# A change to a kernel

A Trainium2 kernel in raw Bass. Each change is traced through the code before it is run; then its result is given, and at the end why.

## The inputs

The reference program's inputs, by name, type and shape:

~~~text
L0_attn_x: float32 [8, 512, 128]
L0_attn_ln1_g: float32 [128]
L0_attn_ln1_b: float32 [128]
L0_attn_Wq: float32 [128, 1024]
L0_attn_Wk: float32 [128, 1024]
L0_attn_Wv: float32 [128, 1024]
L0_attn_Wo: float32 [1024, 128]
L0_attn_ln2_g: float32 [128]
L0_attn_ln2_b: float32 [128]
L0_attn_Wf1: float32 [128, 512]
L0_attn_Wf2: float32 [512, 128]
L0_ffn_gate_w: float32 [128, 8]
L0_ffn_gate_b: float32 [8]
L0_ffn_w1: float32 [8, 128, 512]
L0_ffn_b1: float32 [8, 512]
L0_ffn_w2: float32 [8, 512, 128]
L0_ffn_b2: float32 [8, 128]
~~~

## The kernel

This version passes the check below. Parts that the changes do not touch are left out, as marked.

~~~python
from contextlib import ExitStack
import concourse.bass as bass
from concourse import mybir
F32 = mybir.dt.float32
F32R = mybir.dt.float32r
BF16 = mybir.dt.bfloat16
U32 = mybir.dt.uint32
I32 = mybir.dt.int32
ALU = mybir.AluOpType
ACT = mybir.ActivationFunctionType
AX = mybir.AxisListType
P = 128
B, T, D = 8, 512, 128
# ... lines 14 to 17 left out
NF = 4
F = NF * P
E = 8
# ... lines 21 to 43 stand in the diff
        def sb(name, shape, dt=F32):
            return ctx.enter_context(nc.sbuf_tensor(name, shape, dt))
        def sem(name):
            return ctx.enter_context(nc.semaphore(name))
        wq = [sb(f"wq_{k}", [P, H * DH], F32R) for k in ("hi", "lo")]
        wk = [sb(f"wk_{k}", [P, H * DH], F32R) for k in ("hi", "lo")]
        wv = [sb(f"wv_{k}", [P, H * DH], F32R) for k in ("hi", "lo")]
        wo = [sb(f"wo_{k}", [P, PAIRS * D], F32R) for k in ("hi", "lo")]
        wf1 = [sb(f"wf1_{k}", [P, F], F32R) for k in ("hi", "lo")]
# ... lines 53 to 59 stand in the diff
        causal = sb("causal", [P, P])
        before = sb("before", [P, P], BF16)
# ... lines 62 to 69 left out
        hT = [[sb(f"hT{n}_{k}", [P, T], F32R) for k in ("hi", "lo")] for n in range(2)]
        h2T = [sb(f"h2T_{k}", [P, T], F32R) for k in ("hi", "lo")]
        gT = [sb(f"gT_{k}", [P, NF, T], F32R) for k in ("hi", "lo")]
        oT = [sb(f"oT_{k}", [P, T], F32R) for k in ("hi", "lo")]
# ... lines 74 to 76 left out
        spot = [0]
        def take(n, back=None):
            if back is not None:
                spot[0] = back
            a = spot[0]
            spot[0] += n
            return work[:, a:a + n]
# ... lines 84 to 90 left out
        on = chunks(take(T))
        e_q, e_k = take(T), take(T)
        xln = chunks(take(T))
# ... lines 94 to 117 stand in the diff
        assert spot[0] <= WORK * T
        z = [v_aug[:, n * 2 * T:(n + 1) * 2 * T].rearrange("p (c k d) -> p c k d", c=CH, k=2) for n in range(ZBUF)]
# ... lines 120 to 126 stand in the diff
        rstd = [sb(f"rstd{n}", [P, CH]) for n in range(3)]
        den = sb("den", [P, 2 * CH])
# ... lines 129 to 131 left out
        pe_ = sb("gate_exp", [P, CH, E])
# ... lines 133 to 137 left out
        base = sb("base", [P, E])
# ... lines 139 to 143 left out
        cnt = sb("cnt", [P, E])
        early = sb("early", [P, E + 1])
        low_c = sb("low_c", [P, E])
        high_c = sb("high_c", [P, E])
# ... lines 148 to 162 stand in the diff
            return ctx.enter_context(nc.psum_tensor(name, [P, n * 512], F32))
        bkA, bkB, bkC = (ps(n, 1)[:, :] for n in ("bank_q", "bank_k", "bank_u"))
# ... lines 165 to 167 left out
        bkE, bkF = sc_banks[:, 0:512], sc_banks[:, 512:1024]
        bkG, bkH = o_banks[:, 0:512], o_banks[:, 512:1024]
        bank = [bkA, bkB, bkC, bkE, bkF, bkG, bkH, bkY]
        ld_stage = [sem(f"ld_stage{n}") for n in range(2)]
        ld_wq, ld_wk, ld_wvo, ld_small, ld_w2_b1, ld_b2 = (
            sem(n) for n in ("ld_wq", "ld_wk", "ld_wvo", "ld_small", "ld_w2_b1", "ld_b2"))
        ld_xln, ld_xres = sem("ld_xln"), sem("ld_xres")
        cst, cst_dve, whi, wlo, w1hi, w1lo = (sem(n) for n in ("cst", "cst_dve", "whi", "wlo", "w1hi", "w1lo"))
# ... lines 176 to 181 left out
        ln_st, ln_mv, ln_ve, ln_r, ln_x = ([sem(f"{a}{n}") for n in range(3)]
                                           for a in ("ln_st", "ln_mv", "ln_ve", "ln_r", "ln_x"))
        f1_mm, yt_mm, h2_mm, ff1_mm, ff2_mm, y2_mm, x3_mm, gate_mm, rank_mm = (
            sem(n) for n in ("f1_mm", "yt_mm", "h2_mm", "ff1_mm", "ff2_mm", "y2_mm", "x3_mm", "gate_mm", "rank_mm"))
        h32_sb, h_hi, h_lo, x1_sb, xx_sb, h232_sb, h2_hi, h2_lo, gelu_sb, g_hi, g_lo = (
            sem(n) for n in ("h32_sb", "h_hi", "h_lo", "x1_sb", "xx_sb", "h232_sb", "h2_hi", "h2_lo", "gelu_sb",
                             "g_hi", "g_lo"))
        y2_sb, s3_sb, x3T_sb, lg_sb, lg_st, ex_sb, tp, rk, cnt_sb, rt_sb, dup_sb, x3_st, sct = (
            sem(n) for n in ("y2_sb", "s3_sb", "x3T_sb", "lg_sb", "lg_st", "ex_sb", "tp", "rk", "cnt_sb", "rt_sb", "dup_sb",
                             "x3_st", "sct"))
# ... lines 192 to 200 stand in the diff
            sem(n) for n in ("z_sum", "c_sb", "c_st", "c_mv", "c_ve", "c_r", "c_nm", "c_out"))
        out_st = [sem(f"out_st{n}") for n in range(2)]
# ... lines 203 to 210 stand in the diff
            eng.wait_ge(nh_set, 1)
        block = ctx.enter_context(nc.Block())
        @block.sync
        def _(sp):
            sp.dma_start(xln, x_of(0)).then_inc(ld_xln, 16)
            sp.dma_start(v_aug[:, 0:1024], wq_d).then_inc(ld_wq, 16)
            sp.dma_start(v_aug[:, 1024:2048], wk_d).then_inc(ld_wk, 16)
            sp.dma_start(stage[:, 0, :], wf1_d).then_inc(ld_stage[0], 16)
# ... lines 219 to 234 left out
            def store_x3(b):
                sp.wait_ge(ln_x[2], b + 1)
                sp.dma_start(x3_d[bass.ds(b * T, T), :].rearrange("(c p) d -> p c d", p=P),
                             routed[:, :, 0, 0:D]).then_inc(x3_st, 16)
            load_xln(1)
            sp.dma_start(xres, x_of(0)).then_inc(ld_xres, 16)
            sp.wait_ge(wlo, 6)
            for e in range(2):
# ... lines 243 to 282 stand in the diff
                sp.dma_start(z[i % ZBUF], res_d[i * 2 * T:(i + 1) * 2 * T, :].rearrange(
                    "(c p k) d -> p c k d", p=P, k=2)).then_inc(ld_z[i % ZBUF], 16)
            def store_group(i):
                sp.wait_ge(c_out, (i + 1) * CH)
                sp.dma_start(out_d[i].rearrange("(c p) d -> p c d", p=P), oc[i % 2]).then_inc(out_st[i % 2], 16)
# ... lines 288 to 295 left out
        def _(pe):
            def split3(out, w, wcols, m, mcols, first=True, last=True):
                pe.matmul(out, w[0][:, wcols], m[0][:, mcols], start=first, stop=False)
                pe.matmul(out, w[1][:, wcols], m[0][:, mcols], start=False, stop=False)
                return pe.matmul(out, w[0][:, wcols], m[1][:, mcols], start=False, stop=last)
            def blk(c, n=P):
                return slice(c * n, (c + 1) * n)
            ALLT = slice(0, T)
            def turn(out, src):
                for c in range(CH):
                    mm = pe.transpose(out[:, blk(c)], src(c), ident[:, :])
# ... lines 307 to 328 left out
            def y_t(b, out):
                pe.wait_ge(yT_sb, b + 1)
                turn(out, lambda c: colT[:, blk(c)]).then_inc(yt_mm, 1)
            def h2_t(b, out):
                pe.wait_ge(ln_x[1], b + 1)
                turn(out, lambda c: x1[:, c, :]).then_inc(h2_mm, 1)
            def ffn1(b, f, out):
                if f == 0:
                    pe.wait_ge(h2_lo, b + 1)
                split3(out[:, :], wf1, blk(f), h2T, ALLT).then_inc(ff1_mm, 1)
            def ffn2(b, out):
# ... lines 340 to 344 left out
            def y2_t(b, out):
                pe.wait_ge(y2_sb, b + 1)
                turn(out, lambda c: colT[:, blk(c)]).then_inc(y2_mm, 1)
# ... lines 348 to 479 left out
            pe.wait_ge(cst, CST_ALL)
# ... lines 481 to 486 left out
            for c in range(CH):
                v_proj(0, 0, c, (bkC, bkE, bkF, bkG)[c])
            pe.wait_ge(v_sb, CH)
# ... lines 490 to 549 stand in the diff
            columns(g_last)
# ... lines 551 to 591 stand in the diff
                return act.activation(out, src, ACT.Copy)
            def y_copy(b):
                act.wait_ge(wo_mm, PAIRS * (b + 1))
                copy(colT, bkY[:, :]).then_inc(yT_sb, 1)
            def front_scale(b, reuse):
# ... lines 597 to 599 left out
                act.activation(h32, bkB[:, :], ACT.Identity, bias=cols[:, 1:2], scale=cols[:, 0:1]).then_inc(h32_sb, 1)
# ... lines 601 to 609 left out
            def gelus(b, fs, banks):
                for f in fs:
                    act.wait_ge(ff1_mm, b * NF + f + 1)
                    act.activation(g32[f], banks[f][:, :], ACT.Gelu).then_inc(gelu_sb, 1)
            def g_high(b, fs):
                for f in fs:
                    act.wait_ge(gelu_sb, b * NF + f + 1)
                    copy(gT[0][:, f, :], g32[f]).then_inc(g_hi, 1)
            def y2_copy(b, src):
                act.wait_ge(ff2_mm, b + 1)
                copy(colT, src[:, :]).then_inc(y2_sb, 1)
            def x3_copy(b, src):
                act.wait_ge(x3_mm, b + 1)
                copy(colT, src[:, :]).then_inc(x3T_sb, 1)
            def gate_exp(b):
                act.wait_ge(lg_st, 2 * (b + 1))
                act.activation(pe_[:, :, :], lg[:, :, :], ACT.Exp).then_inc(ex_sb, 1)
# ... lines 627 to 700 left out
            for n, w in enumerate((wf1, wf2)):
                act.wait_ge(ld_stage[n], 16)
                copy(w[0][:, :], stage[:, n, :]).then_inc(whi, 1)
# ... lines 704 to 706 left out
            for c in range(CH):
                v_copy(c + 1, 0, c, (bkC, bkE, bkF, bkG)[c])
# ... lines 709 to 763 stand in the diff
                    act.wait_ge(out_st[n], i0 * 8)
                for c in range(CH):
                    act.activation(oc[n][:, c, :], sc[n][:, c, :], ACT.Identity, bias=nmr[n][:, c:c + 1],
                                   scale=rs_c[n][:, c:c + 1]).then_inc(c_out, 1)
# ... lines 768 to 773 left out
        def _(dve):
            def f32(ap):
                return ap.bitcast(F32)
            def low(out, whole, high):
                return dve.tensor_tensor(out, whole, f32(high), ALU.subtract)
            def ln_stats(k, src, i):
                for c in range(CH):
                    ins = dve.bn_stats(stats[k][:, c, :], src[:, c, :])
# ... lines 782 to 784 left out
                for c in range(CH):
                    ins = dve.bn_aggr(mv[k][:, c, :], stats[k][:, c, :])
                ins.then_inc(ln_mv[k], 1)
            def ln_apply(k, out, src, i):
                dve.wait_ge(ln_r[k], i + 1)
                for c in range(CH):
                    ins = dve.tensor_scalar(out(c), src[:, c, :], mv[k][:, c, 0:1], rstd[k][:, c:c + 1],
# ... lines 792 to 804 left out
            def residual1(b, src):
                dve.wait_ge(yt_mm, b + 1)
                dve.wait_ge(ld_xres, 16 * (b + 1))
                dve.tensor_tensor(x1, bank_chunks(src), xres, ALU.add).then_inc(x1_sb, 1)
            def stats1(b):
                dve.wait_ge(x1_sb, b + 1)
                ln_stats(1, x1, b)
            def norm2(b):
                dve.wait_ge(xx_sb, b + 1)
                ln_apply(1, lambda c: x1[:, c, :], x1, b)
            def low2(b):
                dve.wait_ge(h2_hi, b + 1)
                dve.wait_ge(h232_sb, b + 1)
                low(h2T[1][:, :], h232, h2T[0][:, :]).then_inc(h2_lo, 1)
            def residual2(b, src):
                dve.wait_ge(y2_mm, b + 1)
                dve.tensor_tensor(xx1, bank_chunks(src), xx1, ALU.add).then_inc(s3_sb, 1)
            def stats2(b):
                dve.wait_ge(s3_sb, b + 1)
                ln_stats(2, xx1, b)
            def norm3(b):
                ln_apply(2, lambda c: routed[:, c, 0, 0:D], xx1, b)
# ... lines 827 to 965 left out
            def then(ins):
                planned[0] += 1
# ... lines 968 to 975 stand in the diff
                then(dve.tensor_tensor(lt, ntc[:, :].unsqueeze(1).broadcast_to(eb),
                                       tidx[:, 0:n].unsqueeze(2).broadcast_to(eb), ALU.is_le))
                then(dve.tensor_reduce(en[:, 0:n], lt, AX.X, ALU.add))
                then(dve.tensor_tensor(lt, lt, weight.unsqueeze(1).broadcast_to(eb), ALU.mult))
            def rows_of(at, n):
                lt = le[:, 0:n, :]
# ... lines 982 to 997 stand in the diff
                rows_of(0, EARLY)
# ... lines 999 to 1003 left out
            def plan_counts():
# ... lines 1005 to 1007 left out
                then(dve.tensor_tensor(nt[:, :], nt[:, :], early[:, 0:E], ALU.subtract))
# ... lines 1009 to 1018 stand in the diff
            dve.memset(neg_half[:, :], -0.5).then_inc(nh_set, 1)
# ... lines 1020 to 1022 left out
            for n, w in enumerate((wq, wk)):
                dve.wait_ge(whi, n + 1)
                low(w[1][:, :], v_aug[:, n * 1024:(n + 1) * 1024], w[0][:, :]).then_inc(wlo, 1)
                if n == 0:
                    front_low(0, 0)
            dve.wait_ge(cst, CST_ALL)
            dve.tensor_scalar(base[:, :], iota_e[:, :], float(REGION), None, ALU.mult)
            for n, w in ((2, wv), (3, wo)):
                dve.wait_ge(whi, n + 1)
                low(w[1][:, :], v_aug[:, n * 1024:(n + 1) * 1024], w[0][:, :]).then_inc(wlo, 1)
            dve.wait_ge(wlo, 4)
            dve.memset(va[:, :, :, DH:DV1], 1.0).then_inc(cst_dve, 1)
            q_phis(0, 0)
            k_phis(0, 0)
# ... lines 1037 to 1104 stand in the diff
                dve.wait_ge(z_sum, i + 1)
                x3_of = chunks(x3_all[:, bass.ds(i * T, T)])
                dve.tensor_tensor(sc[k], x3_of, zs[k], ALU.add).then_inc(c_sb, 1)
                dve.wait_ge(c_sb, i + 1)
                for c in range(CH):
                    ins = dve.bn_stats(stats[k][:, c, :], sc[k][:, c, :])
                ins.then_inc(c_st, 1)
                apart(dve)
                dve.wait_ge(c_st, i + 1)
                for c in range(CH):
                    ins = dve.bn_aggr(mv[k][:, c, :], stats[k][:, c, :])
# ... lines 1116 to 1125 left out
        def _(pool):
            def count(v):
                return v if isinstance(v, int) else pool.snap(pool.to_reg(v))
            def rstds(k, i):
                nth = count(i + 1)
# ... lines 1131 to 1136 left out
            def twice(b):
                nth = count(b + 1)
                apart(pool)
                pool.wait_ge(x1_sb, nth)
                pool.tensor_tensor(xx1, x1, xres, ALU.add).then_inc(xx_sb, 1)
            def duplicate(b):
                nth = count(b + 1)
                apart(pool)
                pool.wait_ge(ln_x[2], nth)
                pool.tensor_copy(routed[:, :, 1, 0:D], routed[:, :, 0, 0:D]).then_inc(dup_sb, 1)
            def g_low(b, fs):
                for f in fs:
                    pool.wait_ge(g_hi, b * NF + f + 1)
                    pool.tensor_tensor(gT[1][:, f, :], g32[f], gT[0][:, f, :].bitcast(F32), ALU.subtract
                                       ).then_inc(g_lo, 1)
            def scatter_chunk(b, c):
# ... lines 1153 to 1164 left out
            def then(ins, wait=True):
                n[0] += 1
                ins.then_inc(cst, 1)
                if wait:
                    pool.wait_ge(cst, n[0])
# ... lines 1170 to 1177 left out
            then(pool.affine_select(out=before[:, :], in_=ones_b[:, :], compare_op=ALU.is_gt, fill=0.0, base=0,
                                    pattern=[[1, P]], channel_multiplier=-1), False)
# ... lines 1180 to 1200 stand in the diff
                        scatter_chunk(b - 2, c)
                if b > 0:
# ... lines 1203 to 1209 left out
                if b > 0:
                    routed_free(b - 1)
                    rstds(2, b - 1)
# ... lines 1213 to 1242 stand in the diff
                    pool.wait_ge(c_sb, i - 1)
                zg = z[i % ZBUF]
                pool.tensor_tensor(zs[i % 2], zg[:, :, 0, :], zg[:, :, 1, :], ALU.add).then_inc(z_sum, 1)
            def rs(i, k):
                pool.wait_ge(c_nm, i + 1)
                pool.tensor_scalar(ve[k][:, :], mv[k][:, :, 1], EPS_LN, 1.0, ALU.add, ALU.mult).then_inc(c_ve, 1)
# ... lines 1249 to 1251 left out
                pool.tensor_tensor(nmr[k][:, :], nmr[k][:, :], rs_c[k][:, :], ALU.mult).then_inc(c_r, 1)
# ... lines 1253 to 1274 left out
~~~

## The check

Each version is built for the chip and then run in the instruction-level simulator with its race detector on. The run must end, and the outputs must be finite and agree with the reference within bounds. A version can fail by a data race, a semaphore race, a deadlock, NaN or inf, wrong values, a read of memory that it has not written, or a refusal by the build. The simulator fills memory that was never written with NaN and refuses most reads of bytes that still belong to an earlier tile.

## Change 1, to the kernel above

~~~diff
--- before.py
+++ after.py
@@ -21,23 +21,21 @@
 TOKENS = B * T
 EPS_LN = 1e-5
 EPS_DEN = 1e-6
-REGION = TOKENS + P
-DUMMY = 10
+WIDE = 2 * P
+REGION = TOKENS + WIDE
 ROW = 132
-TILES = 72
-RING = 8
-EARLY = 40
-AHEAD = 2
+TILES = 39
+RING = 4
+EARLY = 16
 PAIR_ROWS = 2 * TOKENS
 PAD_DEST = PAIR_ROWS
-DUMMY_DEST = PAD_DEST + E * P
 ZBUF = 4
 WORK = 19
-RESULTS = DUMMY_DEST + E * P
+RESULTS = PAD_DEST + P
 TWO_ROWS = 2 * T * (B - 2)
 def build(nc, x_d, ln1_g, ln1_b, wq_d, wk_d, wv_d, wo_d, ln2_g, ln2_b, wf1_d, wf2_d,
           gate_w, gate_b, w1_d, b1_d, w2_d, b2_d, out_d):
-    rows_d = nc.dram_tensor("routed_rows", (E * REGION + DUMMY * P, ROW), F32, kind="Internal").ap()
+    rows_d = nc.dram_tensor("routed_rows", (E * REGION + WIDE, ROW), F32, kind="Internal").ap()
     res_d = nc.dram_tensor("expert_results", (RESULTS, D), F32, kind="Internal").ap()
     x3_d = nc.dram_tensor("moe_input", (TOKENS, D), F32, kind="Internal").ap()
     with ExitStack() as ctx:
@@ -53,7 +51,9 @@
         wf2 = [sb(f"wf2_{k}", [P, F], F32R) for k in ("hi", "lo")]
         w1 = [sb(f"w1_{k}", [P, E * F], F32R) for k in ("hi", "lo")]
         w2 = sb("w2", [P, E * F])
-        b1_rows = sb("b1_rows", [P, E * F])
+        b1_cols = sb("b1_cols", [P, E * NF])
+        pads = sb("pads", [P, ROW])
+        w1_now = [[sb(f"w1_now{n}_{k}", [P, F], F32R) for k in ("hi", "lo")] for n in range(2)]
         stage = sb("stage", [P, 2, F])
         b2_rows = stage[:, :, :].rearrange("p a f -> p (a f)")
         ident = sb("ident", [P, P])
@@ -94,24 +94,23 @@
         xres = chunks(take(T))
         h32 = take(T)
         g32 = [take(T) for _ in range(2)]
-        behind = spot[0]
         x1_flat = take(T)
         x1 = chunks(x1_flat)
         xx1 = chunks(take(T))
         colT = take(T)
         h232 = take(T)
         g32 = g32 + [colT, x1_flat]
-        pads = take(E * ROW, behind).rearrange("p (e w) -> p e w", e=E)
-        assert EARLY * P <= TWO_ROWS - E * P
-        xg = [take(ROW, 8 * T if n == 0 else None) for n in range(RING)]
+        assert EARLY * WIDE <= TWO_ROWS - E * (WIDE - 1)
+        xg = [take(2 * ROW, 8 * T if n == 0 else None).rearrange("p (k w) -> p k w", k=2) for n in range(RING)]
         ring_end = spot[0]
-        gt32 = take(E * 32).rearrange("p (e m) -> p e m", e=E)
-        le = take(EARLY * E, ring_end).rearrange("p (t e) -> p t e", e=E)
-        assert TILES + AHEAD - EARLY <= EARLY and spot[0] <= 11 * T
-        hb = [take(F, 0 if n == 0 else None) for n in range(2)]
-        hTe = [take(F) for _ in range(2)]
-        yb = [take(D) for _ in range(2)]
-        yw = [take(D) for _ in range(RING)]
+        MS = TOKENS // WIDE
+        gt32 = take(E * MS).rearrange("p (e m) -> p e m", e=E)
+        REST = TILES - EARLY
+        le = take(max(EARLY, REST) * E, ring_end).rearrange("p (t e) -> p t e", e=E)
+        assert spot[0] <= 11 * T
+        hTe = [take(NF * WIDE, 0 if n == 0 else None).rearrange("p (f r) -> p f r", f=NF) for n in range(2)]
+        yb = [take(2 * D).rearrange("p (k d) -> p k d", k=2) for _ in range(2)]
+        yw = [take(2 * D).rearrange("p (k d) -> p k d", k=2) for _ in range(RING)]
         assert spot[0] <= 8 * T
         x3_all = take(B * T, ring_end)
         xc = x3_all.rearrange("p (b c d) -> p b c d", b=B, c=CH)
@@ -120,7 +119,7 @@
         sc = [chunks(take(T, 0 if n == 0 else None)) for n in range(2)]
         oc = [chunks(take(T)) for _ in range(2)]
         zs = [chunks(take(T)) for _ in range(2)]
-        xT = [[sb(f"xT{n}_{k}", [P, P], F32R) for k in ("hi", "lo")] for n in range(2)]
+        xT = [[sb(f"xT{n}_{k}", [P, WIDE], F32R) for k in ("hi", "lo")] for n in range(2)]
         stats = [sb(f"stats{n}", [P, CH, 6]) for n in range(3)]
         mv = [sb(f"mv{n}", [P, CH, 2]) for n in range(3)]
         ve = [sb(f"ve{n}", [P, CH]) for n in range(3)]
@@ -148,15 +147,15 @@
         nt = sb("nt", [P, E])
         ntc = sb("ntc", [P, E])
         one_e = sb("one_e", [P, E])
-        m32 = sb("m32", [P, 32])
-        tidx = sb("tidx", [P, TILES + AHEAD])
-        en = sb("en", [P, TILES + AHEAD])
-        cx = sb("cx", [P, TILES + AHEAD])
-        tile_e = sb("tile_e", [P, TILES + AHEAD], I32)
-        tile_r = sb("tile_r", [P, TILES + AHEAD], I32)
+        m32 = sb("m32", [P, MS])
+        tidx = sb("tidx", [P, TILES])
+        en = sb("en", [P, TILES])
+        cx = sb("cx", [P, TILES])
+        tile_e = sb("tile_e", [P, TILES], I32)
+        tile_r = sb("tile_r", [P, TILES], I32)
         padi = sb("padi", [P, E], U32)
         pcol = sb("pcol", [P, 1])
-        padf = sb("padf", [P, 2 * E])
+        padf = sb("padf", [P, 1])
         rs_c = [sb(f"rs_c{n}", [P, CH]) for n in range(2)]
         nmr = [sb(f"nmr{n}", [P, CH]) for n in range(2)]
         def ps(name, n):
@@ -192,9 +191,8 @@
         plan, nh_set, pads_dmy, dmy_st, pad_st = (sem(n) for n in ("plan", "nh_set", "pads_dmy", "dmy_st", "pad_st"))
         ld_xg = [sem(f"ld_xg{n}") for n in range(RING)]
         res_st = [sem(f"res_st{n}") for n in range(RING)]
-        xt_mm, l1_mm, ht_mm, l2_mm, xt_hi, xt_lo, hb_sb, ht_a, yb_sb, yw_sb = (
-            sem(n) for n in ("xt_mm", "l1_mm", "ht_mm", "l2_mm", "xt_hi", "xt_lo", "hb_sb", "ht_a", "yb_sb",
-                             "yw_sb"))
+        xt_mm, l1_mm, l2_mm, xt_hi, xt_lo, w1_now_hi, w1_now_lo, ht_a, ht_v, yb_sb, yw_sb = (
+            sem(n) for n in ("xt_mm", "l1_mm", "l2_mm", "xt_hi", "xt_lo", "w1_now_hi", "w1_now_lo", "ht_a", "ht_v", "yb_sb", "yw_sb"))
         ld_x3 = sem("ld_x3")
         ld_z = [sem(f"ld_z{n}") for n in range(ZBUF)]
         z_sum, c_sb, c_st, c_mv, c_ve, c_r, c_nm, c_out = (
@@ -203,8 +201,9 @@
         def x_of(b):
             return x_d[bass.ds(b, 1), :, :].rearrange("o (c p) d -> p (o c) d", p=P)
         CST_ALL = 15
-        PLAN_EARLY = 17
-        PLAN_DONE = PLAN_EARLY + 18
+        PLAN_EARLY = 18
+        PLAN_DONE = PLAN_EARLY + 17
+        HALF = NF // 2
         TP_STEPS = 4
         RK_STEPS = 5
         def apart(eng):
@@ -243,40 +242,39 @@
                 sp.dma_start(stage[:, e, :], w1_d[e]).then_inc(ld_stage[e], 16)
             sp.dma_start(w2[:, :].rearrange("p (e t n) -> p e t n", e=E, t=NF),
                          w2_d.rearrange("e (t p) n -> p e t n", p=P)).then_inc(ld_w2_b1, 16)
-            sp.dma_start(b1_rows[:, :], b1_d.rearrange("e f -> (e f)").partition_broadcast(P)).then_inc(ld_w2_b1, 16)
+            sp.dma_start(b1_cols[:, :].rearrange("p (e f) -> p e f", e=E),
+                         b1_d.rearrange("e (f p) -> p e f", p=P), allow_slow_non_contiguous=True).then_inc(ld_w2_b1, 16)
             for b in range(B):
                 sequence(b)
-            def load_tile(t0, n, reuse):
-                at = sp.value_load(tile_r[0:1, bass.ds(t0 + n, 1)], min_val=0, max_val=E * REGION + (DUMMY - 1) * P)
-                if reuse:
-                    sp.wait_ge(res_st[n], t0 * (16 // RING))
-                sp.dma_start(xg[n], rows_d[bass.ds(at, P), :]).then_inc(ld_xg[n], 16)
+            def load_tile(t):
+                n = t % RING
+                at = sp.value_load(tile_r[0:1, t:t + 1], min_val=0, max_val=E * REGION)
+                if t >= RING:
+                    sp.wait_ge(res_st[n], 32 * (t // RING))
+                sp.dma_start(xg[n], rows_d[bass.ds(at, WIDE), :].rearrange("(p k) w -> p k w", k=2)
+                             ).then_inc(ld_xg[n], 16)
             sp.wait_ge(plan, PLAN_EARLY)
             sp.wait_ge(sct, 16 * 2 * CH * (B - 2))
             sp.wait_ge(k_phi, PAIRS * B)
             for t in range(EARLY):
-                load_tile(t - t % RING, t % RING, t >= RING)
+                load_tile(t)
                 if t == RING - 1:
                     sp.wait_ge(w1lo, E)
                     sp.dma_start(b2_rows, b2_d.rearrange("e f -> (e f)").partition_broadcast(P)).then_inc(ld_b2, 16)
-                if t == 28:
+                if t == 13:
                     store_x3(B - 1)
             sp.wait_ge(plan, PLAN_DONE)
             for e in range(E):
-                at = sp.value_load(padi[0:1, e:e + 1], min_val=0, max_val=E * REGION - P)
-                sp.dma_start(rows_d[bass.ds(at, P), :], pads[:, e, :]).then_inc(pad_st, 16)
+                at = sp.value_load(padi[0:1, e:e + 1], min_val=0, max_val=E * REGION - WIDE)
+                sp.dma_start(rows_d[bass.ds(at, WIDE), :].rearrange("(p k) w -> p k w", k=2),
+                             pads[:, :].unsqueeze(1).broadcast_to([P, 2, ROW])).then_inc(pad_st, 16)
             sp.wait_ge(sct, 16 * 2 * CH * B)
             sp.wait_ge(pad_st, 16 * E)
-            sp.wait_ge(dmy_st, 32)
+            sp.wait_ge(dmy_st, 16)
+            for t in range(EARLY, TILES):
+                load_tile(t)
             for n in range(RING):
-                load_tile(EARLY, n, True)
-            with sp.Fori(EARLY + RING, TILES - RING + 1, RING) as t:
-                for n in range(RING):
-                    load_tile(t, n, True)
-            for n in range(AHEAD):
-                load_tile(TILES, n, True)
-            for n in range(RING):
-                sp.wait_ge(res_st[n], 16 * (TILES // RING))
+                sp.wait_ge(res_st[n], 32 * len(range(n, TILES, RING)))
             def load_group(i):
                 if i >= ZBUF:
                     sp.wait_ge(z_sum, i - ZBUF + 1)
@@ -490,60 +488,52 @@
             for b in range(B):
                 for p in range(PAIRS):
                     step(b, p)
-            X, L, M, Y, R, S = bank[0], bank[2:4], bank[4:6], bank[6], bank[1], bank[7]
+            X, L, Y, R, S = bank[0], bank[2:4], bank[5:7], bank[1], bank[7]
             def expert(t):
-                return pe.value_load(tile_e[0:1, bass.ds(t, 1)], min_val=0, max_val=E - 1)
-            def later(t, k):
-                return not isinstance(t, int) or t >= k
-            def rows_t(t0, n):
-                if n >= RING:
-                    t0, n = t0 + RING, n - RING
-                if later(t0 + n, 1):
-                    pe.wait_ge(xt_lo, t0 + n)
-                pe.wait_ge(ld_xg[n], t0 * (16 // RING) + 16)
-                pe.transpose(X[:, 0:P], xg[n][:, 0:D], ident[:, :]).then_inc(xt_mm, 1)
-            def layer1(t, n, e):
-                if later(t, 2):
-                    pe.wait_ge(hb_sb, t - 1)
+                return pe.value_load(tile_e[0:1, t:t + 1], min_val=0, max_val=E - 1)
+            def rows_t(t):
+                n = t % RING
+                if t >= 1:
+                    pe.wait_ge(xt_lo, t)
+                pe.wait_ge(ld_xg[n], 16 * (t // RING + 1))
+                for k in range(2):
+                    mm = pe.transpose(X[:, blk(k)], xg[n][:, k, 0:D], ident[:, :])
+                mm.then_inc(xt_mm, 1)
+            def layer1(t):
+                pe.wait_ge(w1_now_hi, t + 1)
+                pe.wait_ge(w1_now_lo, t + 1)
                 pe.wait_ge(xt_lo, t + 1)
-                a, out = xT[n % 2], L[n % 2][:, :]
-                pe.matmul(out, a[0][:, :], w1[0][:, bass.ds(e * F, F)], start=True, stop=False)
-                pe.matmul(out, a[1][:, :], w1[0][:, bass.ds(e * F, F)], start=False, stop=False)
-                pe.matmul(out, a[0][:, :], w1[1][:, bass.ds(e * F, F)], start=False, stop=True).then_inc(l1_mm, 1)
-            def hidden_t(t, n):
-                if later(t, 2):
-                    pe.wait_ge(ht_a, t - 1)
-                pe.wait_ge(hb_sb, t + 1)
+                a = xT[t % 2]
                 for f in range(NF):
-                    mm = pe.transpose(M[n % 2][:, blk(f)], hb[n % 2][:, blk(f)], ident[:, :])
-                mm.then_inc(ht_mm, 1)
-            def layer2(t, n, e):
-                if later(t, 1):
-                    pe.wait_ge(yb_sb, t)
+                    if t >= 1 and f % HALF == 0:
+                        pe.wait_ge((ht_a, ht_v)[f // HALF], t)
+                    out = L[f // 2][:, blk(f % 2, WIDE)]
+                    split3(out, w1_now[t % 2], blk(f), a, slice(0, WIDE)).then_inc(l1_mm, 1)
+            def layer2(t, e):
+                if t >= 2:
+                    pe.wait_ge(yb_sb, t - 1)
                 pe.wait_ge(ht_a, t + 1)
-                for f in range(NF):
-                    mm = pe.matmul(Y[:, 0:D], hTe[n % 2][:, blk(f)], w2[:, bass.ds(e * F + f * D, D)],
-                                   start=(f == 0), stop=(f == NF - 1))
+                pe.wait_ge(ht_v, t + 1)
+                for k in range(2):
+                    for f in range(NF):
+                        mm = pe.matmul(Y[t % 2][:, blk(k)], hTe[t % 2][:, f, blk(k)],
+                                       w2[:, bass.ds(e * F + f * D, D)], start=(f == 0), stop=(f == NF - 1))
                 mm.then_inc(l2_mm, 1)
             b = B - 1
-            def ffn1_first():
-                ffn1(b, 0, R)
-                ffn1(b, 1, S)
-            def ffn1_second():
-                pe.wait_ge(gelu_sb, b * NF + 2)
-                ffn1(b, 2, R)
-                ffn1(b, 3, S)
-            def ffn2_tail():
-                pe.wait_ge(gelu_sb, (b + 1) * NF)
-                ffn2(b, R)
+            def ffn1_three():
+                for f, bk in enumerate((bkF, R, S)):
+                    ffn1(b, f, bk)
+            def ffn1_last():
+                pe.wait_ge(gelu_sb, b * NF + 1)
+                ffn1(b, NF - 1, bkF)
             def x3_tail():
                 pe.wait_ge(y2_sb, B)
                 x3_t(b, R)
             def gate_tail():
                 pe.wait_ge(s3_sb, B)
                 gate(b, S)
-            tail = {0: lambda: y_t(b, R), 6: lambda: h2_t(b, S), 9: ffn1_first, 11: ffn1_second, 15: ffn2_tail,
-                    17: lambda: y2_t(b, S), 22: x3_tail, 24: gate_tail, 28: lambda: ranks(b, R)}
+            tail = {0: lambda: y_t(b, R), 1: lambda: h2_t(b, S), 2: ffn1_three, 3: ffn1_last, 5: lambda: ffn2(b, R),
+                    6: lambda: y2_t(b, S), 8: x3_tail, 9: gate_tail, 11: lambda: ranks(b, R)}
             pe.wait_ge(plan, PLAN_EARLY)
             e = {0: expert(0)}
             g_last = B * PAIRS - 1
@@ -551,41 +541,34 @@
             across(g_last)
             wo_acc(g_last - 1)
             pe.wait_ge(cnt_sb, B)
-            rows_t(0, 0)
+            rows_t(0)
             otr(g_last)
-            rows_t(0, 1)
+            rows_t(1)
             wo_acc(g_last)
             pe.wait_ge(ld_w2_b1, 32)
             pe.wait_ge(w1lo, E)
-            layer1(0, 0, e[0])
+            layer1(0)
             for t in range(EARLY):
-                t0, n = t - t % RING, t % RING
+                if t + 2 < EARLY:
+                    rows_t(t + 2)
                 if t + 1 < EARLY:
                     e[t + 1] = expert(t + 1)
-                if t + 2 < EARLY:
-                    rows_t(t0, n + 2)
-                if t + 1 < EARLY:
-                    layer1(t + 1, n + 1, e[t + 1])
-                hidden_t(t, n)
-                if t > 0:
-                    layer2(t - 1, n - 1, e[t - 1])
+                    layer1(t + 1)
+                layer2(t, e[t])
                 if t in tail:
                     tail[t]()
             pe.wait_ge(plan, PLAN_DONE)
-            rows_t(EARLY, 0)
-            rows_t(EARLY, 1)
-            layer1(EARLY, 0, expert(EARLY))
-            with pe.Fori(EARLY, TILES - RING + 1, RING) as t0:
-                e = {}
-                for n in range(RING):
-                    e[n + 1] = expert(t0 + n + 1)
-                    rows_t(t0, n + 2)
-                    layer1(t0 + n + 1, n + 1, e[n + 1])
-                    hidden_t(t0 + n, n)
-                    if n < 2:
-                        e[n - 1] = expert(t0 + n - 1)
-                    layer2(t0 + n - 1, n - 1, e[n - 1])
-            layer2(TILES - 1, RING - 1, expert(TILES - 1))
+            rows_t(EARLY)
+            rows_t(EARLY + 1)
+            e = {EARLY: expert(EARLY)}
+            layer1(EARLY)
+            for t in range(EARLY, TILES):
+                if t + 2 < TILES:
+                    rows_t(t + 2)
+                if t + 1 < TILES:
+                    e[t + 1] = expert(t + 1)
+                    layer1(t + 1)
+                layer2(t, e[t])
         @block.scalar
         def _(act):
             def copy(out, src):
@@ -709,55 +692,76 @@
             for b in range(B):
                 for p in range(PAIRS):
                     step(b, p)
-            X, M, R, S = bank[0], bank[4:6], bank[1], bank[7]
+            X, L, R, S = bank[0], bank[2:4], bank[1], bank[7]
             b = B - 1
-            def rows_hi(t, n):
-                if not isinstance(t, int) or t >= 2:
-                    act.wait_ge(l1_mm, t - 1)
+            def expert(t):
+                return act.value_load(tile_e[0:1, t:t + 1], min_val=0, max_val=E - 1)
+            def rows_hi(t):
                 act.wait_ge(xt_mm, t + 1)
-                copy(xT[n % 2][0][:, :], X[:, 0:P]).then_inc(xt_hi, 1)
-            def hidden_relu(t, n):
-                if not isinstance(t, int) or t >= 2:
-                    act.wait_ge(l2_mm, t - 1)
-                act.wait_ge(ht_mm, t + 1)
-                act.activation(hTe[n % 2][:, 0:F], M[n % 2][:, 0:F], ACT.Relu).then_inc(ht_a, 1)
-            def weigh(t, n):
+                copy(xT[t % 2][0][:, :], X[:, 0:WIDE]).then_inc(xt_hi, 1)
+            def hidden_relu(t, e):
+                act.wait_ge(l1_mm, NF * t + HALF)
+                for f in range(HALF):
+                    ins = act.activation(hTe[t % 2][:, f, :], L[0][:, f * WIDE:(f + 1) * WIDE], ACT.Relu,
+                                         bias=b1_cols[:, bass.ds(e * NF + f, 1)])
+                ins.then_inc(ht_a, 1)
+            def w1_stage(t, e):
+                if t >= 2:
+                    act.wait_ge(l1_mm, NF * (t - 1))
+                copy(w1_now[t % 2][1][:, :], w1[1][:, bass.ds(e * F, F)]).then_inc(w1_now_lo, 1)
+            def weigh(t):
+                n = t % RING
                 act.wait_ge(yb_sb, t + 1)
-                act.activation(yw[n], yb[n % 2], ACT.Copy, scale=xg[n][:, D + 1:D + 2]).then_inc(yw_sb, 1)
+                for k in range(2):
+                    ins = act.activation(yw[n][:, k, :], yb[t % 2][:, k, :], ACT.Copy, scale=xg[n][:, k, D + 1:D + 2])
+                ins.then_inc(yw_sb, 1)
             def h2_tail():
                 scale2(b, S)
                 h2_copy(b)
-            def gelu_tail(fs):
-                gelus(b, fs, (R, S, R, S))
-                g_high(b, fs)
-            tail = {7: h2_tail, 10: lambda: gelu_tail((0, 1)), 13: lambda: gelu_tail((2, 3)),
-                    16: lambda: y2_copy(b, R), 23: lambda: x3_copy(b, R), 26: lambda: gate_exp(b)}
-            rows_hi(0, 0)
+            tail = {1: h2_tail, 2: lambda: gelus(b, range(NF - 1), (bkF, R, S)), 3: lambda: gelus(b, (NF - 1,), (bkF,) * NF), 5: lambda: y2_copy(b, R),
+                    8: lambda: x3_copy(b, R), 9: lambda: gate_exp(b)}
+            rows_hi(0)
             ot_high(B * PAIRS - 1)
-            rows_hi(1, 1)
+            rows_hi(1)
             y_copy(b)
+            act.wait_ge(w1lo, E)
+            act.wait_ge(ld_w2_b1, 32)
+            e = {t: expert(t) for t in range(2)}
+            w1_stage(0, e[0])
+            w1_stage(1, e[1])
+            hidden_relu(0, e[0])
             for t in range(EARLY):
                 if t + 2 < EARLY:
-                    rows_hi(t + 2, (t + 2) % RING)
-                hidden_relu(t, t % RING)
-                if t > 0:
-                    weigh(t - 1, (t - 1) % RING)
+                    rows_hi(t + 2)
+                if t + 1 < EARLY:
+                    hidden_relu(t + 1, e[t + 1])
+                if t + 2 < EARLY:
+                    e[t + 2] = expert(t + 2)
+                    w1_stage(t + 2, e[t + 2])
+                weigh(t)
                 if t in tail:
                     tail[t]()
-            rows_hi(EARLY, 0)
-            rows_hi(EARLY + 1, 1)
             act.wait_ge(x3_st, 16 * B)
             act.wait_ge(pad_st, 16 * E)
             act.wait_ge(plan, PLAN_DONE)
             for i in range(B):
                 act.dma_start(xc[:, i, :, :], x3_d[i * T:(i + 1) * T, :].rearrange("(c p) d -> p c d", p=P)
                               ).then_inc(ld_x3, 16)
-            with act.Fori(EARLY, TILES - RING + 1, RING) as t:
-                for n in range(RING):
-                    rows_hi(t + n + 2, (n + 2) % RING)
-                    hidden_relu(t + n, n)
-                    weigh(t + n - 1, (n - 1) % RING)
-            weigh(TILES - 1, RING - 1)
+            e = {t: expert(t) for t in range(EARLY, EARLY + 2)}
+            w1_stage(EARLY, e[EARLY])
+            w1_stage(EARLY + 1, e[EARLY + 1])
+            rows_hi(EARLY)
+            rows_hi(EARLY + 1)
+            hidden_relu(EARLY, e[EARLY])
+            for t in range(EARLY, TILES):
+                if t + 2 < TILES:
+                    rows_hi(t + 2)
+                if t + 1 < TILES:
+                    hidden_relu(t + 1, e[t + 1])
+                if t + 2 < TILES:
+                    e[t + 2] = expert(t + 2)
+                    w1_stage(t + 2, e[t + 2])
+                weigh(t)
             def group(i0, n, reuse):
                 act.wait_ge(c_r, i0 * 2 + 2 * n + 2)
                 if reuse:
@@ -968,8 +972,8 @@
                 ins.then_inc(plan, 1)
                 dve.wait_ge(plan, planned[0])
             def tiles_by_expert():
-                then(dve.tensor_tensor(gt32[:, :, :], cnt[:, :].unsqueeze(2).broadcast_to([P, E, 32]),
-                                       m32[:, :].unsqueeze(1).broadcast_to([P, E, 32]), ALU.is_gt))
+                then(dve.tensor_tensor(gt32[:, :, :], cnt[:, :].unsqueeze(2).broadcast_to([P, E, MS]),
+                                       m32[:, :].unsqueeze(1).broadcast_to([P, E, MS]), ALU.is_gt))
                 then(dve.tensor_reduce(nt[:, :], gt32[:, :, :], AX.X, ALU.add))
             def experts_of(n, weight):
                 lt, eb = le[:, 0:n, :], [P, n, E]
@@ -982,16 +986,17 @@
                 then(dve.tensor_reduce(cx[:, 0:n], lt, AX.X, ALU.add))
                 then(dve.tensor_tensor(cx[:, 0:n], tidx[:, 0:n], cx[:, 0:n], ALU.subtract))
                 if at > 0:
-                    then(dve.tensor_scalar(cx[:, 0:n], cx[:, 0:n], early[:, 0:1], float(P), ALU.add, ALU.mult))
+                    then(dve.tensor_scalar(cx[:, 0:n], cx[:, 0:n], early[:, 0:1], float(WIDE), ALU.add, ALU.mult))
                 else:
-                    then(dve.tensor_scalar(cx[:, 0:n], cx[:, 0:n], float(P), None, ALU.mult))
-                then(dve.scalar_tensor_tensor(out=tile_r[:, at:at + n], in0=en[:, 0:n], scalar=float(REGION),
+                    then(dve.tensor_scalar(cx[:, 0:n], cx[:, 0:n], float(WIDE), None, ALU.mult))
+                then(dve.scalar_tensor_tensor(out=cx[:, 0:n], in0=en[:, 0:n], scalar=float(REGION),
                                               in1=cx[:, 0:n], op0=ALU.mult, op1=ALU.add))
+                then(dve.tensor_scalar(tile_r[:, at:at + n], cx[:, 0:n], float(E * REGION), None, ALU.min))
                 then(dve.tensor_scalar(tile_e[:, at:at + n], en[:, 0:n], float(E - 1), None, ALU.min))
             def plan_early():
                 then(dve.scalar_tensor_tensor(out=cnt[:, :], in0=iota_e[:, :], scalar=-float(REGION), in1=base[:, :],
                                               op0=ALU.mult, op1=ALU.add))
-                then(dve.tensor_scalar(cnt[:, :], cnt[:, :], -float(P - 1), None, ALU.add))
+                then(dve.tensor_scalar(cnt[:, :], cnt[:, :], -float(WIDE - 1), None, ALU.add))
                 tiles_by_expert()
                 then(dve.tensor_tensor_scan(ntc[:, :], one_e[:, :], nt[:, :], 0.0, ALU.mult, ALU.add))
                 experts_of(EARLY, nt[:, :])
@@ -1009,10 +1014,7 @@
                 then(dve.tensor_tensor_scan(ntc[:, :], one_e[:, :], nt[:, :], 0.0, ALU.mult, ALU.add))
                 then(dve.tensor_tensor(low_c[:, :], early[:, 1:E + 1], early[:, 0:E], ALU.subtract))
                 then(dve.tensor_tensor(high_c[:, :], nt[:, :], low_c[:, :], ALU.subtract))
-            REST = TILES + AHEAD - EARLY
             def plan_padding():
-                then(dve.memset(pads[:, :, :], 0.0))
-                then(dve.tensor_copy(pads[:, :, D].bitcast(U32), padf[:, 0:E]))
                 then(dve.tensor_scalar(padi[:, :], base[:, :], pcol[:, 0:1], None, ALU.add))
                 assert planned[0] == PLAN_DONE, planned
             dve.memset(early[:, E:E + 1], 0.0)
@@ -1037,68 +1039,96 @@
             for n, w in enumerate((wf1, wf2)):
                 dve.wait_ge(whi, n + 5)
                 low(w[1][:, :], stage[:, n, :], w[0][:, :]).then_inc(wlo, 1)
-            dve.wait_ge(dmy_st, 32)
             for b in range(B):
                 for p in range(PAIRS):
                     step(b, p)
-            X, L, Y, R, S = bank[0], bank[2:4], bank[6], bank[1], bank[7]
+            X, L, Y, R, S = bank[0], bank[2:4], bank[5:7], bank[1], bank[7]
             b = B - 1
             def expert(t):
-                return dve.value_load(tile_e[0:1, bass.ds(t, 1)], min_val=0, max_val=E - 1)
-            def rows_lo(t, k):
+                return dve.value_load(tile_e[0:1, t:t + 1], min_val=0, max_val=E - 1)
+            def rows_lo(t):
                 dve.wait_ge(xt_hi, t + 1)
-                low(xT[k % 2][1][:, :], X[:, 0:P], xT[k % 2][0][:, :]).then_inc(xt_lo, 1)
-            def bias1(t, k, e):
-                if not isinstance(t, int) or t >= 2:
-                    dve.wait_ge(ht_mm, t - 1)
-                dve.wait_ge(l1_mm, t + 1)
-                dve.tensor_tensor(hb[k % 2], L[k % 2][:, :], b1_rows[:, bass.ds(e * F, F)], ALU.add).then_inc(hb_sb, 1)
-            def bias2(t, k, e):
-                if not isinstance(t, int) or t >= 2:
+                low(xT[t % 2][1][:, :], X[:, 0:WIDE], xT[t % 2][0][:, :]).then_inc(xt_lo, 1)
+            def w1_stage(t, e):
+                if t >= 2:
+                    dve.wait_ge(l1_mm, NF * (t - 1))
+                dve.tensor_copy(w1_now[t % 2][0][:, :], w1[0][:, bass.ds(e * F, F)]).then_inc(w1_now_hi, 1)
+            def hidden_relu(t, e):
+                dve.wait_ge(l1_mm, NF * (t + 1))
+                for f in range(HALF, NF):
+                    ins = dve.tensor_scalar(hTe[t % 2][:, f, :], L[1][:, (f - HALF) * WIDE:(f - HALF + 1) * WIDE],
+                                            b1_cols[:, bass.ds(e * NF + f, 1)], 0.0, ALU.add, ALU.max)
+                ins.then_inc(ht_v, 1)
+            def bias2(t, e):
+                if t >= 2:
                     dve.wait_ge(yw_sb, t - 1)
                 dve.wait_ge(l2_mm, t + 1)
-                dve.tensor_tensor(yb[k % 2], Y[:, 0:D], b2_rows[:, bass.ds(e * D, D)], ALU.add).then_inc(yb_sb, 1)
-            tail = {1: lambda: residual1(b, R), 2: lambda: stats1(b), 5: lambda: norm2(b), 8: lambda: low2(b),
-                    18: lambda: residual2(b, S), 19: lambda: stats2(b),
-                    21: lambda: norm3(b), 25: lambda: logits(b, S), 27: lambda: top2(b), 29: lambda: place(b, R),
-                    30: plan_counts,
-                    31: lambda: experts_of(REST, high_c[:, :]), 32: lambda: rows_of(EARLY, REST), 33: plan_padding}
+                dve.tensor_tensor(yb[t % 2], Y[t % 2][:, 0:2 * D].rearrange("p (k d) -> p k d", k=2),
+                                  b2_rows[:, bass.ds(e * D, D)].unsqueeze(1).broadcast_to([P, 2, D]), ALU.add
+                                  ).then_inc(yb_sb, 1)
+            def residual1_tail():
+                residual1(b, R)
+                stats1(b)
+            def split_tail(fs):
+                for f in fs:
+                    dve.wait_ge(gelu_sb, b * NF + f + 1)
+                    dve.tensor_copy(gT[0][:, f, :], g32[f]).then_inc(g_hi, 1)
+                for f in fs:
+                    dve.wait_ge(g_hi, b * NF + f + 1)
+                    low(gT[1][:, f, :], g32[f], gT[0][:, f, :]).then_inc(g_lo, 1)
+            def residual2_tail():
+                residual2(b, S)
+                stats2(b)
+            def plan_experts():
+                plan_counts()
+                experts_of(REST, high_c[:, :])
+            def plan_rows():
+                rows_of(EARLY, REST)
+                plan_padding()
+            tail = {0: residual1_tail, 1: lambda: (norm2(b), low2(b)), 3: lambda: split_tail((0, 1)),
+                    4: lambda: split_tail((2, 3)), 6: residual2_tail, 7: lambda: norm3(b), 9: lambda: logits(b, S),
+                    10: lambda: top2(b), 11: lambda: place(b, R), 12: plan_experts, 13: plan_rows}
             g_last = B * PAIRS - 1
             states(g_last)
             ot_low(g_last - 1)
             place(B - 2, bkA)
             normalise(g_last)
-            e = {0: expert(0)}
-            rows_lo(0, 0)
+            rows_lo(0)
             ot_low(g_last)
-            rows_lo(1, 1)
+            rows_lo(1)
             dve.wait_ge(ld_w2_b1, 32)
             dve.wait_ge(ld_b2, 16)
-            bias1(0, 0, e[0])
+            dve.wait_ge(w1lo, E)
+            e = {t: expert(t) for t in range(2)}
+            w1_stage(0, e[0])
+            w1_stage(1, e[1])
+            hidden_relu(0, e[0])
             for t in range(EARLY):
+                if t + 2 < EARLY:
+                    rows_lo(t + 2)
                 if t + 1 < EARLY:
-                    e[t + 1] = expert(t + 1)
+                    hidden_relu(t + 1, e[t + 1])
                 if t + 2 < EARLY:
-                    rows_lo(t + 2, t)
-                if t + 1 < EARLY:
-                    bias1(t + 1, t + 1, e[t + 1])
-                if t > 0:
-                    bias2(t - 1, t - 1, e[t - 1])
+                    e[t + 2] = expert(t + 2)
+                    w1_stage(t + 2, e[t + 2])
+                bias2(t, e[t])
                 if t in tail:
                     tail[t]()
-            rows_lo(EARLY, 0)
-            rows_lo(EARLY + 1, 1)
-            bias1(EARLY, 0, expert(EARLY))
-            with dve.Fori(EARLY, TILES - RING + 1, RING) as t0:
-                e = {}
-                for k in range(RING):
-                    e[k + 1] = expert(t0 + k + 1)
-                    rows_lo(t0 + k + 2, k)
-                    bias1(t0 + k + 1, k + 1, e[k + 1])
-                    if k < 2:
-                        e[k - 1] = expert(t0 + k - 1)
-                    bias2(t0 + k - 1, k - 1, e[k - 1])
-            bias2(TILES - 1, RING - 1, expert(TILES - 1))
+            e = {t: expert(t) for t in range(EARLY, EARLY + 2)}
+            w1_stage(EARLY, e[EARLY])
+            w1_stage(EARLY + 1, e[EARLY + 1])
+            rows_lo(EARLY)
+            rows_lo(EARLY + 1)
+            hidden_relu(EARLY, e[EARLY])
+            for t in range(EARLY, TILES):
+                if t + 2 < TILES:
+                    rows_lo(t + 2)
+                if t + 1 < TILES:
+                    hidden_relu(t + 1, e[t + 1])
+                if t + 2 < TILES:
+                    e[t + 2] = expert(t + 2)
+                    w1_stage(t + 2, e[t + 2])
+                bias2(t, e[t])
             def group(i, k, reuse):
                 if reuse:
                     dve.wait_ge(c_out, (i - 1) * CH)
@@ -1180,21 +1210,19 @@
             fl = dict(allow_small_or_imprecise_dtypes=True)
             then(pool.iota(iota_e[:, :], [[1, E]], base=0, channel_multiplier=0, **fl), False)
             then(pool.iota(dest[:, :, :], [[2 * P, CH], [1, 2]], base=0, channel_multiplier=2, **fl), False)
-            then(pool.iota(m32[:, :], [[P, 32]], base=0, channel_multiplier=0, **fl), False)
-            then(pool.iota(tidx[:, :], [[1, TILES + AHEAD]], base=0, channel_multiplier=0, **fl), False)
+            then(pool.iota(m32[:, :], [[WIDE, MS]], base=0, channel_multiplier=0, **fl), False)
+            then(pool.iota(tidx[:, :], [[1, TILES]], base=0, channel_multiplier=0, **fl), False)
             then(pool.iota(pcol[:, :], [[0, 1]], base=0, channel_multiplier=1, **fl), False)
-            then(pool.iota(padf[:, :], [[P, 2 * E]], base=PAD_DEST, channel_multiplier=1, **fl), False)
+            then(pool.iota(padf[:, :], [[0, 1]], base=PAD_DEST, channel_multiplier=1, **fl), False)
             then(pool.memset(one_e[:, :], 1.0), False)
             then(pool.memset(routed[:, :, :, D + 2:ROW], 0.0), False)
-            then(pool.memset(pads[:, :, :], 0.0), False)
+            then(pool.memset(pads[:, :], 0.0), False)
             pool.wait_ge(cst, n[0])
             assert n[0] == CST_ALL
-            pool.tensor_copy(pads[:, :, D].bitcast(U32), padf[:, E:2 * E]).then_inc(pads_dmy, 1)
+            pool.tensor_copy(pads[:, D:D + 1].bitcast(U32), padf[:, :]).then_inc(pads_dmy, 1)
             pool.wait_ge(pads_dmy, 1)
-            for block0, blocks in ((0, E), (E, DUMMY - E)):
-                at = E * REGION + block0 * P
-                pool.dma_start(rows_d[at:at + blocks * P, :].rearrange("(e p) w -> p e w", p=P),
-                               pads[:, 0:blocks, :]).then_inc(dmy_st, 16)
+            pool.dma_start(rows_d[E * REGION:E * REGION + WIDE, :].rearrange("(p k) w -> p k w", k=2),
+                           pads[:, :].unsqueeze(1).broadcast_to([P, 2, ROW])).then_inc(dmy_st, 16)
             def sequence(b):
                 if b > 1:
                     for c in range(CH):
@@ -1213,30 +1241,30 @@
                     duplicate(b - 1)
             for b in range(B):
                 sequence(b)
-            def store(t, k):
-                nth = count(t + 1)
+            def store(t):
+                n = t % RING
                 apart(pool)
-                pool.wait_ge(yw_sb, nth)
-                pool.indirect_dma_start(res_d, bass.IndirectOffsetOnAxis(xg[k][:, D:D + 1].bitcast(U32), 0),
-                                        yw[k], None).then_inc(res_st[k], 16)
+                pool.wait_ge(yw_sb, t + 1)
+                for k in range(2):
+                    pool.indirect_dma_start(res_d, bass.IndirectOffsetOnAxis(xg[n][:, k, D:D + 1].bitcast(U32), 0),
+                                            yw[n][:, k, :], None).then_inc(res_st[n], 16)
             b = B - 1
             def stats3_tail():
                 routed_free(b)
                 rstds(2, b)
-            tail = {0: lambda: scatter_chunk(b - 1, 2), 1: lambda: rstds(1, b), 2: lambda: scatter_chunk(b - 1, 3),
-                    3: lambda: twice(b), 11: lambda: g_low(b, (0, 1)), 14: lambda: g_low(b, (2, 3)),
-                    18: stats3_tail, 20: lambda: duplicate(b),
-                    28: lambda: scatter_chunk(b, 0), 29: lambda: scatter_chunk(b, 1),
-                    30: lambda: scatter_chunk(b, 2), 31: lambda: scatter_chunk(b, 3)}
-            for c in range(2):
-                scatter_chunk(b - 1, c)
+            def scatter_two(bs, c):
+                scatter_chunk(bs, c)
+                scatter_chunk(bs, c + 1)
+            tail = {0: lambda: rstds(1, b), 1: lambda: twice(b), 2: lambda: scatter_two(b - 1, 2),
+                    6: stats3_tail, 7: lambda: duplicate(b), 12: lambda: scatter_two(b, 0),
+                    13: lambda: scatter_two(b, 2)}
+            scatter_two(b - 1, 0)
             for t in range(EARLY):
-                store(t, t % RING)
+                store(t)
                 if t in tail:
                     tail[t]()
-            with pool.Fori(EARLY, TILES - RING + 1, RING) as t:
-                for k in range(RING):
-                    store(t + k, k)
+            for t in range(EARLY, TILES):
+                store(t)
             def group(i):
                 pool.wait_ge(ld_z[i % ZBUF], 16 * (i // ZBUF + 1))
                 if i >= 2:
~~~

### Trace

1. Hunks in order.
- Constants: WIDE=256, REGION, TILES=39, RING=4, EARLY=16, RESULTS=PAD_DEST+P; res_d shrinks.
- SBUF: b1_rows becomes b1_cols; pads and w1_now are new; xT is widened.
- Work area: xg, gt32, le, hTe, yb and yw are resized; hb is gone.
- Semaphores: hb_sb and ht_mm go; w1_now_hi, w1_now_lo and ht_v arrive. Plan counts become 18 and +17.
- SP: unrolled loads, pad stores, one dummy block, final res_st waits.
- PE: X=bank 0, L=banks 2,3, Y=banks 5,6; hidden transposes are gone; the tail is remapped, with bkF added.
- ACT and DVE: each takes half the relu and half the w1 staging; the last batch's gT split moves to DVE.
- Plan: tile size 256 and a clamp on tile_r.
- Pool: two indirect stores per tile; g_low leaves the tail.

2. Space. hTe takes 2*1024 elements from 0, yb 2*256, yw 4*256: the end is 3584 = 7T, within 8T. xg is 4*264=1056 from 4096, so ring_end=5152, as before. le needs 23*8=184, ending at 5336, below 5632. The SBUF tensors lose 16 KiB of b1_rows and gain about 11 KiB. Lines 84 to 90 are left out, so the owner of 6.5T to 7T is not visible. yw[3] is first written at tile 3, after PE has passed `wo_acc(g_last)` and DVE has passed `normalise(g_last)`.

3. Are 39 tiles enough? The sum of ceil(c/256) over 8 experts with 8192 rows is at most (8192+8*255)/256, so 39. For the early part, 16*256=4096 against 6144-2040=4104, so at least 16 full tiles exist. `-float(WIDE - 1)` with m32 = 0,256,... counts full tiles. An expert can hold 4096 rows, so MS=16 suffices. A dummy has en=E and cx nonnegative; `float(E * REGION), None, ALU.min` pins it to the one dummy block, which rows_d holds.

4. Plan counts. rows_of gains one instruction, so PLAN_EARLY is 18. The later part gains one and loses two from plan_padding, giving 17. The assert agrees.

5. Tile loads. `load_tile(4)` waits for res_st[0] at 32, both stores of tile 0. `load_tile(13)` waits for 96 on slot 1, tiles 1, 5 and 9. The last waits are 320, 320, 320 and 288, for 10+10+10+9=39 tiles. Each waits for every increment issued so far, so the shared semaphore is not met by a partial mixture.

6. xT reuse: `rows_hi` lost its l1_mm wait. Can ACT overwrite xT[0] for tile 2 while layer1(0) reads it? rows_hi(2) waits for xt_mm at 3, set by rows_t(2), issued after layer1(0). The Trainium skill (TensorE: Matmul & The Clock Gate) states that MATMULs start and complete in program order, and a transpose is one. The same holds at t=16, where rows_t(16) follows layer2(15).

7. hTe reuse: hidden_relu(2) writes hTe[0], read by layer2(0). It waits for layer1(2), at PE trip 1, and layer2(0) is in trip 0. The same order closes it.

8. L banks. layer1(t) waits for ht_a>=t before bank 2 and ht_v>=t before bank 3. ACT reads bank 2 only after l1_mm 4t+2; DVE reads bank 3 only after 4t+4. The two start flags in one bank belong to groups run one after the other, so clearing the bits loses nothing. Y[t%2] waits for yb_sb at t-1; bias2(t-2) was its reader.

9. w1_now. w1_stage(2) waits for l1_mm 4, which is layer1(0). Tile 16 waits for 60, layer1(14). PE waits for both counts at t+1. ACT reads tile_e after rows_hi(0), which follows PE's PLAN_EARLY wait; later reads follow PLAN_DONE.

10. Operands. L[f//2] holds transposed hidden rows, so index f*128+p is on partition p and matches `b1_d.rearrange("e (f p) -> p e f", p=P)`. The relu inputs are one PSUM tensor plus a [P,1] SBUF scalar. layer2 contracts over hidden with F32 on both sides.

11. Deadlock in the tail. DVE trip 1 runs norm2, then low2. norm2 needs xx_sb from Pool, after store(1), which needs weigh(1) and bias2(1), both ahead of the tails. PE h2_t then feeds ACT h2_tail, which feeds low2. Trip 2: ffn1_three waits for h2_lo. Trip 3: ffn1_last waits for gelu 0 to free bkF. Trip 4: DVE splits 2 and 3. Trip 5: ffn2. At trip 13 SP needs norm3 from trip 7. No cycle appears.

12. Removed wait before `ffn2(b, R)`. R held f=1. DVE emits no g_lo before waiting for gelu_sb of f=1, so a g_lo wait covers R; ffn2's own waits (lines 340 to 344) are left out. colT is g32[2], and y2_copy follows ff2_mm.

13. g_hi and g_lo get DVE increments for batch 7. Residual2 of batch 6 on DVE comes after ffn2(6), which consumed the earlier increments, so a lower count is not met by the new ones, as far as the printed lines show.

14. pads. Pool writes the zeros and ids before the dummy DMA. SP's pad stores follow the sct wait, whose DMAs Pool issued after `pool.wait_ge(pads_dmy, 1)`. The DVE dmy_st wait went with the overlay of pads on the work area.

15. Result destinations. Padding rows now name PAD_DEST+p for every expert, both k halves and all dummy tiles. In one indirect DMA the indices stay unique, since rows of one k step by two and ids are i//2. Across DMAs they repeat: k=0 and k=1 of a dummy tile write the same rows with no wait between. The old code gave each expert and each stored dummy tile its own rows. The Trainium skill (DMA: Bandwidth & Descriptors) says two DMAs through one engine are not ordered. The values are zeros from weight 0, and the groups read only rows below PAIR_ROWS. Wrong values cannot follow; whether the detector records runtime indices of an indirect store is not settled by the code. Early tile reads already run beside scatters into rows_d, so whole-tensor treatment is excluded.

16. Final phase. sc, oc and zs overlay hTe, yb and yw. zs writes follow ld_z, which SP issues after all res_st waits. x3_all loads wait for x3_st, pad_st and PLAN_DONE.

17. Weighing. Counts, banks, slots and values close. The riskiest access is the repeated write of PAD_DEST rows; it is harmless to the result, since `res_d[i * 2 * T:(i + 1) * 2 * T, :]` never reaches them, but it could be reported as a DRAM race. The forecast is a pass, with that race as the main alternative.

Verdict before the run: it passes the check (chance of passing: 64 in 100).

### Result

The version failed with a data race.

~~~text
RaceCondition: Single-core race (core 0)
WRITE(expert_results) without proper synchronization with prior op WRITE(expert_results) that updates res_st1 to 144, but this WRITE only waited on res_st1 >= 128. Both are SDMA packets (numbered per (queue, engine) ring, over the whole run, in the order their producers registered them): prior is packet #99 on SWDGE queue 0 (qPoolDynamic) engine 0; current is packet #100 on SWDGE queue 0 (qPoolDynamic) engine 0: same ring (engine 0), but no packet from #99 up to (not including) #100 carries DMB or WB, and a bit on the later packet itself orders nothing before it. Remedy: DMB or WB on the earli [cut]
Prior Instruction I-15764 :  PL DMACopy out=[dt.float32@expert_results_set:[[128, 8320], [1, 128]]] in=[dt.float32@work_set+2816:[[9728, 128], [1, 128]], dt.uint32@work_set+4488:[[9728, 128], [1, 1]], R[Pool_last_index_15762]] queue=qPoolDynamic mode=Copy oob_is_err=True cce_op=AluOpType.bypass single_packet=False ant_dge_precooked=False  update:S[res_st1]+=16
Current Instruction I-15767 :  PL DMACopy out=[dt.float32@expert_results_set:[[128, 8320], [1, 128]]] in=[dt.float32@work_set+2944:[[9728, 128], [1, 128]], dt.uint32@work_set+4620:[[9728, 128], [1, 1]], R[Pool_last_index_15765]] queue=qPoolDynamic mode=Copy oob_is_err=True cce_op=AluOpType.bypass single_packet=False ant_dge_precooked=False  update:S[res_st1]+=16
~~~

## Trying a fix

Step 15 names it. Counts 128 and 144 of res_st1 mark tile 17: I-15764 is its k=0 store, I-15767 k=1, one ring, no wait between. Neighbouring tiles, dummies included, share PAD_DEST rows too. Each late store needs its predecessor's completion; ordering them keeps the compact padding.

~~~diff
--- before.py
+++ after.py
@@ -1247,4 +1247,7 @@
                 pool.wait_ge(yw_sb, t + 1)
                 for k in range(2):
+                    if t >= EARLY:
+                        q = t - 1 + k
+                        pool.wait_ge(res_st[q % RING], 32 * (q // RING) + 32 - 16 * k)
                     pool.indirect_dma_start(res_d, bass.IndirectOffsetOnAxis(xg[n][:, k, D:D + 1].bitcast(U32), 0),
                                             yw[n][:, k, :], None).then_inc(res_st[n], 16)
~~~

From tile 16 each store waits for the full count of the one before: 144 before tile 17's k=1, 160 before tile 18's k=0. The 16 early tiles are full, so they name no padding row. Every awaited increment is already issued and later ones follow the wait, so neither a deadlock nor a semaphore race should arise. Space and plan counts stay. The remaining risk is a later fault in the unrolled phase that this race hid. Chance of passing: 83 in 100.

The patched version passed the check.

By the code the late stores now finish one after another, and the run shows no second fault in the check; the patched version was not run on a chip. The patch cures the fault for the check, with more order than needed: full late tiles wait too, as does tile 16's k=0. It gives up the overlap of late stores. Separate padding rows for each expert and each k, with separate dummy blocks, would be another place to mend.

## Why change 1 failed

The deciding rule is the message's, and the Trainium skill (DMA: Bandwidth & Descriptors) agrees: within one ring a write is not ordered after an earlier write. Before the change, `[[P, 2 * E]]` gave each expert its own padding rows, and the dummies eight more sets. By the code a chip's output is unharmed: both writers store zeros, and the output groups read only below `PAIR_ROWS`.

On a chip. Only the checker objects to this; by the code and the pages no harm to the result on a chip follows (not run).

The trace in hindsight. Step 15 reached this kind of pair of writes, "k=0 and k=1 of a dummy tile write the same rows with no wait between", then left open "whether the detector records runtime indices of an indirect store". The kernel that passed narrows that question, and the message settles it. In that kernel, `store` of consecutive tiles went to different `res_st` semaphores with no wait for the earlier one, all into `res_d`; a check of the whole tensor would have refused it. That alone leaves room for indirect stores that go unchecked, but the message names two of them, so their actual rows are compared. With rows compared, equal rows in unordered stores are a race whatever the values, and the check fails on any data race.

The pair is not special to dummy tiles: the broadcast pad block puts it in any tile that holds both rows of a pair with one destination. Step 17 let the harmless value outweigh an ordering fault. Recounted, the numbers of steps 2 to 5 and 9 hold. In the patched version the rows still repeat, but each late store waits for the one before.

To carry over. When a change merges the dump rows of padding, or splits one indirect store into two, check that no two unordered stores can name the same row; equal or unread values do not excuse a write pair from the race detector.
